# Three-layer graph convolution with residual and layer normalisation

A Trainium2 kernel in raw Bass, and a series of changes to it. Each change is traced through the code, then its result is given.

The kernel loads the edge list, turns it with PE transposes, counts node degrees with one-hot matmuls into `ps_d`, and derives `dinv`. The vector engine and ACT scale `xs` by `dinv`, and SP stores it to `table[0]`. In each of three phases the Pool engine gathers up to 18 slots of rows per window from `table[phase]` (for the first window of phase 0 from `x`), the vector engine builds the selection matrix `sel`, and PE sums the slots into `ps_acc`; in the first two phases ACT and PE then apply the weights and SP stores the next table. A matmul of `ones` with `counts` into `ps_T` yields the control values, such as `general_i` and `need_i`, on which the window path depends. Semaphores order all engines, and the last phase adds the residual and normalises.

## The inputs

The reference program's inputs, by name, type and shape:

~~~text
x: float32 [6250, 256]
src: int32 [100000]
dst: int32 [100000]
L0_gnn_W1: float32 [256, 512]
L0_gnn_b1: float32 [512]
L0_gnn_W2: float32 [512, 512]
L0_gnn_b2: float32 [512]
L0_gnn_W3: float32 [512, 256]
L0_gnn_b3: float32 [256]
~~~

## The kernel

This version passes the check below. Parts that the changes do not touch are left out, as marked.

~~~python
from contextlib import ExitStack
import concourse.bass as bass
from concourse import mybir
from concourse.alu_op_type import AluOpType as ALU
F32 = mybir.dt.float32
BF16 = mybir.dt.bfloat16
I32 = mybir.dt.int32
ACT = mybir.ActivationFunctionType
AX = mybir.AxisListType
P = 128
SLOTS = 18
FRONT = 9
GROUPS = [range(0, 1), range(1, 3), range(3, 6), range(6, 9), range(9, 12), range(12, 15), range(15, 18)]
SURE = 16
ORDER = [*range(0, SURE - 1), *range(SURE, SLOTS), SURE - 1]
HOT_DVE = 32
HOT_ACT = 4
HALF = 64
HOT = HOT_DVE + HOT_ACT
LAST_PLACES = [(1, 2, 4), (3, 5, 5), (5, 9, 12)]
BIG = 1 << 20
LN_EPS = 1e-5
def gnn_program(nc, x, src, dst, W1, b1, W2, b2, W3, b3, out):
    N, C = x.shape
    E = src.shape[0]
    HID = W1.shape[1]
    T = -(-N // P)
    LAST = N - (T - 1) * P
    CH = -(-E // P)
    RA = -(-CH // P)
    COLS = RA * P
    WHOLE = E // P
    REST = E - WHOLE * P
    SWEEP = -(-CH // SLOTS)
    HALVES = 2 * T
    LATE = (T - 1) * P
    KC, KH = C // P, HID // P
    WIDTH = [C, HID, C]
    HSTEPS = -(-CH // (2 * HOT))
    XG = 7
    XSTEPS = T // XG
    X_BY = [(0, 1), (0, 2), (1, 1), (0, 3), (1, 2), (0, 4), (1, 3)]
    assert len(X_BY) == XSTEPS
    assert SWEEP * SLOTS <= COLS and CH + SLOTS <= COLS and 2 * HSTEPS * HOT <= COLS
    assert XG * XSTEPS == T and 1 < REST and 0 < LAST < P
    ctx = ExitStack()
    with ctx:
        def sb(name, shape, dt=F32):
            return ctx.enter_context(nc.sbuf_tensor(name, shape, dt))
        def sem(name):
            return ctx.enter_context(nc.semaphore(name))
        table = [nc.dram_tensor(f"table{i}", (T * P, w), F32).ap() for i, w in enumerate(WIDTH)]
        places = nc.dram_tensor("places", (SLOTS, P), I32).ap()
        raw_src = sb("raw_src", [P, RA, P], I32)
        raw_dst = sb("raw_dst", [P, RA, P], I32)
        raw_next = sb("raw_next", [P, RA, P], I32)
        srcT = sb("srcT", [P, COLS], I32)
        dstT = sb("dstT", [P, COLS], I32)
# ... lines 59 to 71 left out
        hi_i = work[1][:, 0:COLS].bitcast(I32)
        viol = work[0][:, 0:COLS]
        before = work[0][:, COLS:COLS + (T + 1) * RA].rearrange("p (t a) -> p t a", a=RA)
        in_tile = work[1][:, 0:SLOTS * T].rearrange("p (k t) -> p k t", t=T)
        of_tile = work[1][:, SLOTS * T:2 * SLOTS * T].rearrange("p (k t) -> p k t", t=T)
        late_hot = work[1][:, 0:P * SLOTS // 2].bitcast(BF16).rearrange(
            "p (k j) -> p k j", j=P)
        first_hot = work[0][:, 0:P * SLOTS // 2].bitcast(BF16).rearrange(
            "p (k j) -> p k j", j=P)
        few = sb("few", [P, P], I32)
        ids = sb("ids", [P, T * P], I32)
        row_i = sb("row_i", [P, 1], I32)
# ... lines 84 to 92 left out
        root = sb("root", [P, T])
        dinv = sb("dinv", [P, T])
        place = sb("place", [SLOTS, P], I32)
        tile_i = sb("tile_i", [P, SLOTS], I32)
        src_dinv = sb("src_dinv", [P, SLOTS])
        ends = sb("ends", [P, RA])
        firsts = sb("firsts", [P, T + 1])
        counts = sb("counts", [P, T + 2])
        ctl = sb("ctl", [1, T + 2])
        moved = sb("moved", [1, T])
# ... lines 103 to 111 left out
        early_dst = sb("early_dst", [P, SLOTS], I32)
        late = sb("late", [P, P])
        w1 = sb("w1", [P, KC, HID])
        w2 = sb("w2", [P, KH, HID])
# ... lines 116 to 119 left out
        eps = sb("eps", [P, 1])
        xs = sb("xs", [P, T, C])
        idx = sb("idx", [P, SLOTS], I32)
        acc = sb("acc", [P, HID])
# ... lines 124 to 135 left out
        ps_acc = ctx.enter_context(nc.psum_tensor("ps_acc", [P, HID], F32))
        ps_T = ctx.enter_context(nc.psum_tensor("ps_T", [P, HID], F32))
        ps_h = ctx.enter_context(nc.psum_tensor("ps_h", [P, 512], F32))
        ps_o = ctx.enter_context(nc.psum_tensor("ps_o", [P, HID], F32))
        ps_e = [ctx.enter_context(nc.psum_tensor(f"ps_e{i}", [P, 512], F32)) for i in range(2)]
        ps_d = ctx.enter_context(nc.psum_tensor("ps_d", [P, 512], F32))
        ps_l = ctx.enter_context(nc.psum_tensor("ps_l", [P, 512], F32))
# ... lines 143 to 168 left out
        counts_done = sem("counts_done")
        counts_in = sem("counts_in")
        root_done = sem("root_done")
        control_done = sem("control_done")
# ... lines 173 to 181 left out
        late_made = sem("late_made")
        late_summed = sem("late_summed")
        x_scaled = [sem("x_scaled_v"), sem("x_scaled_a")]
        table0_out = sem("table0_out")
        pool_step = sem("pool_step")
        act_step = sem("act_step")
# ... lines 188 to 191 left out
        back_ready = sem("back_ready")
        landed = [sem(f"landed{g}") for g in range(len(GROUPS))]
        opened = sem("opened")
        front_used = sem("front_used")
# ... lines 196 to 216 left out
        def nth(phase, t):
            return phase * T + t
        def nth_window(phase, t, per, w):
            return (phase * T + t) * per + w
        @block.sync
        def _(sp):
            def edge_loads(to, of, shift, edges_in):
                cut = [(RA - 1) * P * P + shift, WHOLE * P + shift]
                q = WHOLE - (RA - 1) * P
                sp.dma_start(to[:, 0:RA - 1, :],
                             of[shift:cut[0]].rearrange("(a q p) -> q a p", q=P, p=P)).then_inc(edges_in, 16)
                sp.dma_start(to[0:q, RA - 1, :],
                             of[cut[0]:cut[1]].rearrange("(q p) -> q p", p=P)).then_inc(edges_in, 16)
                sp.dma_start(to[q:q + 1, RA - 1, 0:REST - shift],
                             of[cut[1]:E].rearrange("(q p) -> q p", q=1)).then_inc(edges_in, 16)
            sp.sem_inc(made_free, 1)
            sp.sem_inc(y3_free, 1)
            sp.wait_ge(cleared, 1)
            edge_loads(raw_dst, dst, 0, dst_in)
            sp.wait_ge(cleared, 2)
            edge_loads(raw_src, src, 0, src_in)
            sp.wait_ge(cleared, 3)
            edge_loads(raw_next, dst, 1, next_in)
            sp.wait_ge(cleared, 4)
            for g in range(XSTEPS):
                lo_t, hi_t = g * XG, (g + 1) * XG
                n = hi_t - lo_t - (g == XSTEPS - 1)
                sp.dma_start(xs[:, lo_t:lo_t + n, :],
                             x[lo_t * P:(lo_t + n) * P, :].rearrange("(t p) c -> p t c", p=P)).then_inc(x_in, 16)
            sp.dma_start(xs[0:LAST, T - 1, :], x[(T - 1) * P:N, :]).then_inc(x_in, 16)
            sp.wait_ge(place_done, 1)
            sp.dma_start(places[:, :], place[:, :]).then_inc(place_out, 16)
            sp.wait_ge(place_out, 16)
            sp.dma_start(src_wide, places.rearrange("(a k) p -> a k p", a=1).broadcast_to([P, SLOTS, P])).then_inc(wide_in, 16)
            for g in range(XSTEPS):
                by, nth_of = X_BY[g]
                sp.wait_ge(x_scaled[by], nth_of)
                sp.dma_start(table[0][g * XG * P:(g + 1) * XG * P, :].rearrange("(t p) c -> p t c", p=P),
                             xs[:, g * XG:(g + 1) * XG, :]).then_inc(table0_out, 16)
            def phases(per):
                for phase in range(3):
                    width = WIDTH[phase]
                    if phase == 0:
                        sp.wait_ge(table0_out, 16 * XSTEPS)
                    else:
                        sp.wait_ge(stored, 16 * T * phase)
                    def own_rows(t):
                        sp.wait_ge(acc_used, nth(phase, t) + 1)
                        sp.dma_start(acc[:, 0:width], table[phase][bass.ds(t * P, P), :]).then_inc(own_in, 16)
                    def store(t):
                        sp.wait_ge(made_ready, nth(phase, t) + 1)
                        w = WIDTH[phase + 1]
                        sp.dma_start(table[phase + 1][bass.ds(t * P, P), :], made[:, 0:w]).then_inc(stored, 16)
                        sp.wait_ge(stored, 16 * nth(phase, t) + 16)
                        sp.sem_inc(made_free, 1)
                    def residual(t, n):
                        if not isinstance(t, int) or t > 0:
                            sp.wait_ge(y_step, 2 * t - 1)
                        sp.dma_start(res[0:n, :], x[bass.ds(t * P, n), :]).then_inc(res_in, 16)
                    def result(t, n):
                        sp.wait_ge(y_ready, t + 1)
                        sp.dma_start(out[bass.ds(t * P, n), :], y3[0:n, :]).then_inc(y_stored, 16)
                        sp.wait_ge(y_stored, 16 * t + 16)
                        sp.sem_inc(y3_free, 1)
                    own_rows(0)
                    if phase < 2:
                        with sp.Fori(1, T) as t:
                            own_rows(t)
                            store(t - 1)
                        store(T - 1)
                    else:
                        residual(0, P)
                        with sp.Fori(1, T - 1) as t:
                            own_rows(t)
                            residual(t, P)
                            result(t - 1, P)
                        own_rows(T - 1)
                        residual(T - 1, LAST)
                        result(T - 2, P)
                        result(T - 1, LAST)
                sp.wait_ge(stored, 16 * 2 * T)
                sp.wait_ge(y_stored, 16 * T)
# ... lines 299 to 305 left out
        def _(pool):
            nc.gpsimd.iota(few[:, :], pattern=[[1, P]], base=0, channel_multiplier=0).then_inc(iota_done, 1)
            nc.gpsimd.iota(row_i[:, :], pattern=[[0, 1]], base=0, channel_multiplier=1).then_inc(iota_done, 1)
            pool.wait_ge(src_kept, 1)
            for k in range(SLOTS):
                g = next(i for i, s in enumerate(GROUPS) if k in s)
                pool.indirect_dma_start(
                    out=rows[:, k, 0:C], out_offset=None, in_=x[:, :],
                    in_offset=bass.IndirectOffsetOnAxis(ap=srcT[:, k:k + 1], axis=0)).then_inc(landed[g], 16)
            nc.gpsimd.iota(ids[:, :], pattern=[[1, T * P]], base=0, channel_multiplier=0).then_inc(iota_done, 1)
            pool.wait_ge(wide_in, 16)
            pool.wait_ge(ident_done, 1)
            nc.gpsimd.tensor_scalar(is_here, src_wide, row_f[:, 0:1], None, ALU.is_equal).then_inc(here_done, 1)
            def gather(phase, k, nodes=T * P):
                g = next(i for i, s in enumerate(GROUPS) if k in s)
                pool.indirect_dma_start(
                    out=rows[:, k, 0:WIDTH[phase]], out_offset=None, in_=table[phase][0:nodes, :],
                    in_offset=bass.IndirectOffsetOnAxis(ap=idx[:, k:k + 1], axis=0)).then_inc(landed[g], 16)
            def gather_if(need, phase, k, at_least):
                g = next(i for i, s in enumerate(GROUPS) if k in s)
                with pool.If(need >= at_least):
                    gather(phase, k)
                with pool.Else():
                    pool.inc_swdge_sem([landed[g]], [16])
            def window(phase, v, need, nodes=T * P):
                pool.wait_ge(front_idx, v + 1)
                pool.sem_inc(pool_step, 1)
                if need is None:
                    gather(phase, 0, nodes)
                else:
                    gather_if(need, phase, 0, SLOTS)
                for k in range(1, FRONT):
                    gather(phase, k, nodes)
                pool.wait_ge(back_idx, v + 1)
                pool.sem_inc(pool_step, 1)
                for k in range(FRONT, SLOTS):
                    if need is None or k < SURE:
                        gather(phase, k, nodes)
                    else:
                        gather_if(need, phase, k, k)
            def one_window():
                for phase in range(3):
                    if phase == 0:
                        pool.wait_ge(table0_out, 16 * XSTEPS)
                        pool.sem_inc(pool_step, 1)
                    else:
                        pool.wait_ge(stored, 16 * (T * phase - 1))
                        pool.sem_inc(pool_step, 1)
                        window(phase, nth(phase, 0), None, LATE)
                        pool.wait_ge(stored, 16 * T * phase)
                        pool.sem_inc(pool_step, 1)
                    with pool.Fori(1, T) as t:
                        need = pool.value_load(need_i[0:1, bass.ds(t, 1)], min_val=0, max_val=99)
                        window(phase, nth(phase, t), need)
            def sweeps():
                for phase in range(3):
                    if phase == 0:
                        pool.wait_ge(table0_out, 16 * XSTEPS)
                    else:
                        pool.wait_ge(stored, 16 * T * phase)
                    pool.sem_inc(pool_step, 1)
                    if phase == 0:
                        with pool.Fori(1, SWEEP) as w:
                            window(phase, w, None)
                    with pool.Fori(1 if phase == 0 else 0, T) as t:
                        with pool.Fori(0, SWEEP) as w:
                            window(phase, nth_window(phase, t, SWEEP, w), None)
            pool.wait_ge(control_done, 1)
            general = pool.value_load(general_i[0:1, 0:1], min_val=0, max_val=1)
            with pool.If(general == 0):
# ... lines 376 to 379 left out
        def _(v_):
            v = nc.vector
            done = [0]
            def step(ins):
                done[0] += 1
                ins.then_inc(dve, 1)
                v_.wait_ge(dve, done[0])
            v.memset(raw_dst[:, RA - 1, :], -1).then_inc(cleared, 1)
            v.memset(raw_src[:, RA - 1, :], 0).then_inc(cleared, 1)
            v.memset(raw_next[:, RA - 1, :], BIG).then_inc(cleared, 1)
            v.memset(xs[:, T - 1, :], 0.0).then_inc(cleared, 1)
            v.memset(ones[:, :], 1.0)
            v.memset(eps[:, :], LN_EPS)
            v.memset(zeros[:, :], 0.0).then_inc(ones_done, 1)
            v_.wait_ge(iota_done, 2)
            step(v.tensor_copy(row_f[:, :], row_i[:, :]))
            v.tensor_scalar(ident[:, :], few[:, :], row_f[:, 0:1], None, ALU.is_equal).then_inc(ident_done, 1)
            v.tensor_scalar(upper[:, :], few[0:HALF, :], float(HALF), row_f[0:HALF, 0:1], ALU.subtract, ALU.is_equal)
            step(v.tensor_copy(steps_f[:, :], few[:, :]))
            v.tensor_copy(steps[:, :, :], steps_f[:, 0:HALVES].unsqueeze(2).broadcast_to([P, HALVES, HOT_DVE])).then_inc(steps_done, 1)
            v_.wait_ge(dst_in, 16 * 3)
            v.tensor_copy(dst_f, raw_dst[:, :, :].rearrange("p a b -> p (a b)")).then_inc(dst_float, 1)
            for a in range(RA):
                v_.wait_ge(edge_turned, a + 1)
                v.tensor_copy(dstT[:, a * P:(a + 1) * P], ps_e[a % 2][:, 0:P]).then_inc(edge_kept, 1)
            v_.wait_ge(edge_kept, RA)
            v.tensor_scalar(lo_i, dstT[:, :], HALF - 1, None, ALU.bitwise_and).then_inc(split_i, 1)
            step(v.tensor_scalar(hi_i, dstT[:, :], HALF.bit_length() - 1, None, ALU.arith_shift_right))
            v.tensor_copy(hi[:, :], hi_i).then_inc(split_done, 1)
            v_.wait_ge(src_in, 16 * 3)
            v.tensor_scalar(place[:, :], raw_src[0:SLOTS, 0, :], P - 1, None, ALU.bitwise_and).then_inc(place_done, 1)
            v_.wait_ge(split_done, 2)
            v_.wait_ge(steps_done, 1)
            with v_.Fori(0, HSTEPS) as i:
                for b in range(2):
                    v_.wait_ge(hot_used, 2 * i + b + 1)
                    c0 = (2 * i + b) * HOT
                    v.tensor_tensor(hot_v[b][:, 0:HALF, :], steps[:, 0:HALF, :],
                                    lo[:, bass.ds(c0, HOT_DVE)].unsqueeze(1).broadcast_to([P, HALF, HOT_DVE]), ALU.is_equal)
                    v.tensor_tensor(hot_v[b][:, HALF:, :], steps[:, :, :],
                                    hi[:, bass.ds(c0, HOT_DVE)].unsqueeze(1).broadcast_to([P, HALVES, HOT_DVE]),
                                    ALU.is_equal).then_inc(hot_made_v, 1)
            v_.wait_ge(next_in, 16 * 3)
            v_.wait_ge(hot_used, 2 * HSTEPS + 1)
            v.tensor_scalar(firsts[:, :], few[:, 0:T + 1], float(P), None, ALU.mult)
            step(v.tensor_copy(ends[:, :], raw_next[:, :, P - 2]))
            step(v.tensor_tensor(before, ends[:, :].unsqueeze(1).broadcast_to([P, T + 1, RA]),
                                 firsts[:, :].unsqueeze(2).broadcast_to([P, T + 1, RA]), ALU.is_lt))
            step(v.tensor_reduce(counts[:, 0:T + 1], before, AX.X, ALU.add))
            step(v.tensor_tensor(viol, raw_dst[:, :, :].rearrange("p a b -> p (a b)"),
                                 raw_next[:, :, :].rearrange("p a b -> p (a b)"), ALU.is_gt))
            v.tensor_reduce(counts[:, T + 1:T + 2], viol, AX.X, ALU.add).then_inc(counts_in, 1)
            v_.wait_ge(deg_done, 1)
            v.tensor_scalar(deg[:, :, :], ps_d[0:HALF, 0:HALVES].rearrange("p (t h) -> p h t", h=2), 1.0, None,
                            ALU.add).then_inc(deg_done, 1)
            v_.wait_ge(root_done, 1)
            v.reciprocal(dinv[:, :], root[:, :]).then_inc(dinv_done, 1)
            v_.wait_ge(dinv_done, 1)
            v_.wait_ge(x_in, 16 * (XSTEPS + 1))
            for g in range(XSTEPS):
                if X_BY[g][0] == 0:
                    t0 = g * XG
                    v.tensor_tensor(xs[:, t0:t0 + XG, :], xs[:, t0:t0 + XG, :],
                                    dinv[:, t0:t0 + XG].unsqueeze(2).broadcast_to([P, XG, C]),
                                    ALU.mult).then_inc(x_scaled[0], 1)
            def prepare(n, t, base, part):
                if part == 0:
                    v_.wait_ge(front_used, n + 1)
                elif not isinstance(n, int) or n > 0:
                    v_.wait_ge(opened, n + 1)
                k = part * FRONT
                v.tensor_copy(idx[:, k:k + FRONT], srcT[:, bass.ds(base + k, FRONT)]).then_inc((front_idx, back_idx)[part], 1)
                v.tensor_tensor(sel[:, k:k + FRONT, :],
                                ids[:, bass.ds(t * P, P)].unsqueeze(1).broadcast_to([P, FRONT, P]),
                                dstT[:, bass.ds(base + k, FRONT)].unsqueeze(2).broadcast_to([P, FRONT, P]),
                                ALU.is_equal).then_inc((front_ready, back_ready)[part], 1)
            v.tensor_scalar(tile_i[:, :], srcT[:, 0:SLOTS], P.bit_length() - 1, None, ALU.arith_shift_right)
            step(v.memset(src_dinv[:, :], 0.0))
            step(v.tensor_tensor(in_tile, few[:, 0:T].unsqueeze(1).broadcast_to([P, SLOTS, T]),
                                 tile_i[:, :].unsqueeze(2).broadcast_to([P, SLOTS, T]), ALU.is_equal))
            v_.wait_ge(src_dinv_spread, 1)
            for part, ps in enumerate((ps_h, ps_o)):
                ks = slice(part * FRONT, part * FRONT + FRONT)
                ins = v.tensor_tensor(of_tile[:, ks, :], ps[:, 0:FRONT * T].rearrange("p (k t) -> p k t", t=T),
                                      in_tile[:, ks, :], ALU.mult)
            step(ins)
            v.tensor_reduce(src_dinv[:, :], of_tile, AX.X, ALU.add).then_inc(src_dinv_done, 1)
            v_.wait_ge(src_dinv_done, 1)
            for g, group in enumerate(GROUPS):
                if group[0] < FRONT:
                    v_.wait_ge(landed[g], 16 * len(group))
            v.tensor_tensor(rows[:, 0:FRONT, 0:C], rows[:, 0:FRONT, 0:C],
                            src_dinv[:, 0:FRONT].unsqueeze(2).broadcast_to([P, FRONT, C]), ALU.mult).then_inc(front_scaled, 1)
            v_.wait_ge(iota_done, 3)
            v_.wait_ge(src_kept, RA)
            v_.wait_ge(hot_used, 2 * HSTEPS + 2)
            prepare(0, 0, 0, 0)
            prepare(0, 0, 0, 1)
            v_.wait_ge(counts_done, 1)
            step(v.tensor_copy(ctl[:, :], ps_T[0:1, 0:T + 2]))
            step(v.tensor_tensor(moved[:, :], ctl[:, 1:T + 1], ctl[:, 0:T], ALU.subtract))
            v.tensor_scalar(odd[:, 0, :], moved[:, :], float(FRONT), None, ALU.is_lt)
            step(v.tensor_scalar(odd[:, 1, :], moved[:, :], float(SLOTS - 1), None, ALU.is_gt))
            step(v.tensor_reduce(bad[:, 0:1], odd[:, :, :].rearrange("p a b -> p (a b)"), AX.X, ALU.add))
            step(v.tensor_tensor(bad[:, 1:2], bad[:, 0:1], ctl[:, T + 1:T + 2], ALU.add))
            step(v.tensor_scalar(bad[:, 2:3], bad[:, 1:2], 0.0, None, ALU.is_gt))
            v.tensor_copy(general_i[:, :], bad[:, 2:3])
            v.tensor_copy(base_i[:, :], ctl[:, 0:T + 1])
            v.tensor_copy(need_i[:, 1:T], moved[:, 1:T])
            v.memset(need_i[:, 0:1], 99)
            v.tensor_copy(slot0_i[:, 1:T + 1], moved[:, :])
            v.memset(slot0_i[:, 0:1], 0).then_inc(control_done, 1)
            v_.wait_ge(control_done, 1)
            def early_and_late():
                v.tensor_tensor(late_hot, ids[:, LATE:LATE + P].unsqueeze(1).broadcast_to([P, SLOTS, P]),
                                srcT[:, 0:SLOTS].unsqueeze(2).broadcast_to([P, SLOTS, P]), ALU.is_equal)
                v.tensor_tensor(first_hot, few[:, :].unsqueeze(1).broadcast_to([P, SLOTS, P]),
                                dstT[:, 0:SLOTS].unsqueeze(2).broadcast_to([P, SLOTS, P]), ALU.is_equal).then_inc(late_made, 1)
                v.tensor_scalar(keep[:, :], srcT[:, 0:SLOTS], LATE, None, ALU.is_lt)
                step(v.tensor_scalar(above[:, 0, :], dstT[:, 0:SLOTS], 1, None, ALU.add))
                v.tensor_tensor(early_src[:, :], srcT[:, 0:SLOTS], keep[:, :], ALU.mult)
                step(v.tensor_tensor(above[:, 1, :], above[:, 0, :], keep[:, :], ALU.mult))
                step(v.tensor_scalar(early_dst[:, :], above[:, 1, :], 1, None, ALU.subtract))
            def prepare_early(n, part):
                if part == 0:
                    v_.wait_ge(front_used, n + 1)
                else:
                    v_.wait_ge(window_done, n)
                k = part * FRONT
                v.tensor_copy(idx[:, k:k + FRONT], early_src[:, k:k + FRONT]).then_inc((front_idx, back_idx)[part], 1)
                v.tensor_tensor(sel[:, k:k + FRONT, :], few[:, :].unsqueeze(1).broadcast_to([P, FRONT, P]),
                                early_dst[:, k:k + FRONT].unsqueeze(2).broadcast_to([P, FRONT, P]),
                                ALU.is_equal).then_inc((front_ready, back_ready)[part], 1)
            def take_sum(phase, n, tile, first):
                v_.wait_ge(window_done, n + 1)
                if first:
                    v_.wait_ge(own_in, 16 * (tile + 1))
                w = WIDTH[phase]
                v.tensor_tensor(acc[:, 0:w], ps_acc[:, 0:w], acc[:, 0:w], ALU.add).then_inc(sum_taken, 1)
            def finish(t, taken):
                v_.wait_ge(sum_taken, taken)
                v.scalar_tensor_tensor(y1[:, :], acc[:, 0:C], dinv[:, bass.ds(t, 1)], b3b[:, :], ALU.mult, ALU.add).then_inc(acc_used, 1)
                v_.wait_ge(acc_used, nth(2, t) + 2)
                v_.wait_ge(res_in, 16 * (t + 1))
                v.scalar_tensor_tensor(y2[:, :], y1[:, :], 0.0, res[:, :], ALU.max, ALU.add).then_inc(y_step, 1)
                v_.wait_ge(y_step, 2 * t + 1)
                v.bn_stats(stats[:, :], y2[:, :]).then_inc(y_step, 1)
# ... lines 527 to 532 left out
                v_.wait_ge(y3_free, t + 1)
                v.tensor_scalar(y3[:, :], y2[:, :], mv[:, 0:1], rstd[:, 0:1], ALU.subtract, ALU.mult).then_inc(y_ready, 1)
            def base_of(t):
                return v_.value_load(base_i[0:1, bass.ds(t, 1)], min_val=0, max_val=CH - 1)
            def one_window():
                def steady(phase, t):
                    n = nth(phase, t)
                    base = base_of(t)
                    prepare(n, t, base, 0)
                    take_sum(phase, n - 1, n - 1, True)
                    prepare(n, t, base, 1)
                    if phase == 2:
                        finish(t - 1, n + 1)
                for phase in range(3):
                    if phase == 0:
                        steady(phase, 1)
                        early_and_late()
                        steady(phase, 2)
                        v_.wait_ge(late_summed, 1)
                        v.tensor_copy(late[:, :], ps_l[:, 0:P])
                    with v_.Fori(3 if phase == 0 else 1, T) as t:
                        steady(phase, t)
                    n = nth(phase, T)
                    if phase < 2:
                        prepare_early(n, 0)
                    take_sum(phase, n - 1, n - 1, True)
                    if phase < 2:
                        prepare_early(n, 1)
                    if phase == 2:
                        finish(T - 1, n + 1)
            def sweeps():
                def tile_sweep(phase, t, prepared=False):
                    tile = nth(phase, t)
                    def one(w, first, prepared=False):
                        n = nth_window(phase, t, SWEEP, w)
                        if not prepared:
                            prepare(n, t, w * SLOTS, 0)
                            prepare(n, t, w * SLOTS, 1)
                        v_.wait_ge(sum_taken, n + 1)
                        take_sum(phase, n, tile, first)
                    one(0, True, prepared)
                    with v_.Fori(1, SWEEP) as w:
                        one(w, False)
                    if phase == 2:
                        finish(t, (tile + 1) * SWEEP + 1)
                tile_sweep(0, 0, True)
                for phase in range(3):
                    with v_.Fori(1 if phase == 0 else 0, T) as t:
                        tile_sweep(phase, t)
# ... lines 582 to 587 left out
        def _(act):
# ... lines 589 to 591 left out
            nc.scalar.activation(lo[:, :], lo_i, ACT.Copy).then_inc(split_done, 1)
            act.wait_ge(next_in, 16 * 3)
            act.dma_start(w1[:, :, :], W1.rearrange("(k p) n -> p k n", p=P)).then_inc(weights_in, 16)
            act.dma_start(w2[:, :, :], W2.rearrange("(k p) n -> p k n", p=P)).then_inc(weights_in, 16)
            act.dma_start(w3[:, :, :], W3.rearrange("(k p) n -> p k n", p=P)).then_inc(weights_in, 16)
            act.dma_start(b3b[:, :], b3.rearrange("(a c) -> a c", a=1).broadcast_to([P, C])).then_inc(weights_in, 16)
            with nc.allow_non_contiguous_dma(reason="two bias vectors, one value to a partition"):
                act.dma_start(b1T[:, :], b1.rearrange("(m p) -> p m", p=P)).then_inc(weights_in, 16)
# ... lines 600 to 609 left out
                    for c in range(HOT_ACT):
                        nc.scalar.activation(away[:, b, c, 0:HALF], steps_f[:, 0:HALF], ACT.Abs, bias=lo[:, bass.ds(c0 + c, 1)], scale=-1.0)
                        last = nc.scalar.activation(away[:, b, c, HALF:], steps_f[:, 0:HALVES], ACT.Abs,
                                                    bias=hi[:, bass.ds(c0 + c, 1)], scale=-1.0)
                    last.then_inc(away_done, 1)
                    act.wait_ge(away_done, 2 * i + b + 1)
                    nc.scalar.activation(hot_a[b][:, :, :], away[:, b, :, :], ACT.Relu, bias=ones[:, 0:1],
                                         scale=-1.0).then_inc(hot_made_a, 1)
            act.wait_ge(deg_done, 3)
            nc.scalar.activation(root[:, :], ps_l[:, 0:T], ACT.Sqrt).then_inc(root_done, 1)
            act.wait_ge(dinv_done, 1)
            act.wait_ge(x_in, 16 * (XSTEPS + 1))
            for g in range(XSTEPS):
                if X_BY[g][0] == 1:
                    for t in range(g * XG, (g + 1) * XG):
                        ins = nc.scalar.activation(xs[:, t, :], xs[:, t, :], ACT.Copy, scale=dinv[:, t:t + 1])
                    ins.then_inc(x_scaled[1], 1)
            for a in range(1, RA):
                act.wait_ge(src_turned, a + 1)
                nc.scalar.activation(srcT[:, a * P:(a + 1) * P], ps_e[a % 2][:, 0:P], ACT.Copy).then_inc(src_kept, 1)
            act.wait_ge(src_dinv_done, 1)
            for k in range(FRONT, SLOTS):
                for g, group in enumerate(GROUPS):
                    if k == group[0]:
                        act.wait_ge(landed[g], 16 * len(group))
                ins = nc.scalar.activation(rows[:, k, 0:C], rows[:, k, 0:C], ACT.Copy, scale=src_dinv[:, k:k + 1])
            ins.then_inc(back_scaled, 1)
            act.sem_inc(acc_used, 1)
            act.wait_ge(weights_in, 16 * 6)
            def scale(phase, t, per):
                n = nth(phase, t)
                w = WIDTH[phase]
                act.wait_ge(sum_taken, (n + 1) * per + 1)
                act.sem_inc(act_step, 1)
                nc.scalar.activation(agg[:, 0:w], acc[:, 0:w], ACT.Copy, scale=dinv[:, bass.ds(t, 1)]).then_inc(agg_ready, 1)
                act.wait_ge(agg_ready, n + 1)
                act.sem_inc(acc_used, 1)
            def relu_T(ps, bias, m):
                nc.scalar.activation(hT[:, m * P:(m + 1) * P], ps, ACT.Relu,
                                     bias=bias[:, m:m + 1]).then_inc(hT_ready, 1)
            def tile(phase, t, per):
# ... lines 651 to 665 left out
                act.sem_inc(act_step, 1)
                nc.scalar.activation(made[:, 0:w], ps_o[:, 0:w], ACT.Copy, scale=dinv[:, bass.ds(t, 1)]).then_inc(made_ready, 1)
            def deviation(t):
                act.wait_ge(var_ready, 2 * t + 1)
                nc.scalar.activation(sd[:, :], mv[:, 1:2], ACT.Sqrt, bias=eps[:, 0:1]).then_inc(sd_ready, 1)
            def phases(per):
                for phase in range(2):
                    with act.Fori(0, T) as t:
                        tile(phase, t, per)
                with act.Fori(0, T) as t:
                    deviation(t)
# ... lines 677 to 683 left out
        def _(pe):
# ... lines 685 to 689 left out
            def turn_edges(of, floated, turned_, kept, blocks):
                pe.wait_ge(floated, 1)
                for a in blocks:
                    if a >= 2:
                        pe.wait_ge(kept, a - 1)
                    nc.tensor.transpose(ps_e[a % 2][:, 0:P], of[:, a * P:(a + 1) * P], ident[:, :]).then_inc(turned_, 1)
            turn_edges(dst_f, dst_float, edge_turned, edge_kept, range(RA))
            pe.wait_ge(edge_kept, RA)
            turn_edges(src_f, src_float, src_turned, src_kept, range(1))
            pe.wait_ge(ones_done, 1)
            mm(ps_d[0:HALF, 0:HALVES], zeros[:, 0:HALF], zeros[:, 0:HALVES], start=True, stop=False, skip_group_check=True)
            with pe.Fori(0, HSTEPS) as i:
                for b in range(2):
                    n = 2 * i + b + 1
                    def add(place, tile):
                        return mm(ps_d[0:HALF, 0:HALVES], place, tile, start=False, stop=False, skip_group_check=True)
                    pe.wait_ge(hot_made_v, n)
                    for c in range(HOT_DVE):
                        add(hot_v[b][:, 0:HALF, c], hot_v[b][:, HALF:, c])
                    pe.wait_ge(hot_made_a, n)
                    for c in range(HOT_ACT):
# ... lines 711 to 715 left out
            mm(ps_l[:, 0:T], ident[0:HALF, :], deg[:, 0, :], start=True, stop=False)
            mm(ps_l[:, 0:T], upper[:, :], deg[:, 1, :], start=False, stop=True).then_inc(deg_done, 1)
            pe.wait_ge(here_done, 1)
            pe.wait_ge(dinv_done, 1)
# ... lines 720 to 723 left out
            turn_edges(src_f, src_float, src_turned, src_kept, range(1, RA))
            pe.wait_ge(counts_in, 1)
            mm(ps_T[:, 0:T + 2], ones[:, :], counts[:, :], start=True, stop=True).then_inc(counts_done, 1)
            def slots(phase, n, ks, first, need=None):
                w = WIDTH[phase]
                for k in ks:
                    for g, s in enumerate(GROUPS):
                        if k == next(o for o in ORDER if o in s):
                            pe.wait_ge(landed[g], 16 * len(s) * (n + 1))
                    if k == 0:
                        pe.wait_ge(front_ready, n + 1)
# ... lines 735 to 749 left out
            def turn(phase, t):
                n = nth(phase, t)
                pe.wait_ge(agg_ready, n + 1)
                for m in range(WIDTH[phase] // P):
                    ins = nc.tensor.transpose(ps_T[:, m * P:(m + 1) * P], agg[:, m * P:(m + 1) * P], ident[:, :])
                ins.then_inc(turned, 1)
            def hidden(t):
                pe.wait_ge(aggT_ready, t + 1)
                for m in range(KH):
                    for k in range(KC):
                        ins = mm(hidden_banks[m], w1[:, k, m * P:(m + 1) * P], aggT[:, k * P:(k + 1) * P],
                                 start=(k == 0), stop=(k == KC - 1))
                    ins.then_inc(h_done, 1)
            def product(phase, t):
                n = nth(phase, t)
                w = WIDTH[phase + 1]
                wt = w2 if phase == 0 else w3
                for m in range(KH):
                    pe.wait_ge(hT_ready, KH * n + m + 1)
                    ins = mm(ps_o[:, 0:w], hT[:, m * P:(m + 1) * P], wt[:, m, :], start=(m == 0), stop=(m == KH - 1))
                ins.then_inc(o_done, 1)
            def one_window():
                for phase in range(3):
                    def first_rows(t):
                        at = pe.value_load(slot0_i[0:1, bass.ds(t, 1)], min_val=0, max_val=SLOTS - 1)
                        return rows[:, bass.ds(at, 1), 0:WIDTH[phase]].rearrange("p a w -> p (a w)")
                    def steady(t, places):
                        n = nth(phase, t)
                        need = pe.value_load(need_i[0:1, bass.ds(t, 1)], min_val=0, max_val=99)
                        at_turn, at_hidden, at_product = places
                        slots(phase, n, ORDER[0:at_turn], first_rows(t))
                        if phase < 2:
                            turn(phase, t - 1)
                        slots(phase, n, ORDER[at_turn:at_hidden], None, need)
                        if phase == 0:
                            hidden(t - 1)
                        slots(phase, n, ORDER[at_hidden:at_product], None, need)
                        if phase < 2:
                            product(phase, t - 1)
                        slots(phase, n, ORDER[at_product:], None, need)
                    if phase > 0:
                        n = nth(phase, 0)
                        slots(phase, n, ORDER[:-1], rows[:, 0, 0:WIDTH[phase]])
                        pe.wait_ge(made_ready, n)
                        mm(ps_acc[:, 0:WIDTH[phase]], late[:, :], made[:, 0:WIDTH[phase]], start=False, stop=False)
                        slots(phase, n, ORDER[-1:], None)
                    if phase == 0:
                        steady(1, (5, 9, 12))
                        pe.wait_ge(late_made, 1)
                        for k in range(SLOTS):
                            ins = mm(ps_l[:, 0:P], late_hot[:, k, :], first_hot[:, k, :], start=(k == 0), stop=(k == SLOTS - 1))
                        ins.then_inc(late_summed, 1)
                        steady(2, (5, 9, 12))
                    with pe.Fori(3 if phase == 0 else 1, T - 1) as t:
                        steady(t, (5, 9, SLOTS if phase == 1 else 12))
                    steady(T - 1, LAST_PLACES[phase])
                    if phase < 2:
                        turn(phase, T - 1)
                        if phase == 0:
                            hidden(T - 1)
                        product(phase, T - 1)
            def sweeps():
                def rest(phase, t, w0):
                    with pe.Fori(w0, SWEEP) as w:
                        slots(phase, nth_window(phase, t, SWEEP, w), ORDER, rows[:, 0, 0:WIDTH[phase]])
                    if phase < 2:
                        turn(phase, t)
                        if phase == 0:
                            hidden(t)
                        product(phase, t)
                rest(0, 0, 1)
                for phase in range(3):
                    with pe.Fori(1 if phase == 0 else 0, T) as t:
                        rest(phase, t, 0)
# ... lines 824 to 833 left out
_INS = ['x', 'src', 'dst', 'L0_gnn_W1', 'L0_gnn_b1', 'L0_gnn_W2', 'L0_gnn_b2', 'L0_gnn_W3', 'L0_gnn_b3']
def kernel(**inputs):
# ... lines 836 to 841 left out
    for name in _INS:
        a = _np.ascontiguousarray(inputs[name])
        arrays[f"in_{name}_dram"] = a
        args.append(nc.dram_tensor(f"in_{name}_dram", a.shape, _mybir.dt.from_np(a.dtype), kind="ExternalInput").ap())
    out = nc.dram_tensor("out_0_dram", inputs["x"].shape, _mybir.dt.float32, kind="ExternalOutput").ap()
# ... lines 847 to 850 left out
~~~

## The check

Each version is built for the chip and then run in the instruction-level simulator with its race detector on. The run must end, and the outputs must be finite and agree with the reference within bounds. A version can fail by a data race (a PSUM bank conflict among them), a semaphore race, a deadlock, NaN or inf, wrong values, a read of memory that it has not written, or a refusal by the build. The simulator fills memory that was never written with NaN and refuses most reads of bytes that still belong to an earlier tile.

## Change 1, to the kernel above

~~~diff
--- before.py
+++ after.py
@@ -475,6 +475,15 @@
             v_.wait_ge(hot_used, 2 * HSTEPS + 2)
             prepare(0, 0, 0, 0)
             prepare(0, 0, 0, 1)
+            v_.wait_ge(next_in, 16 * 3)
+            v.tensor_scalar(firsts[:, :], few[:, 0:T + 1], float(P), None, ALU.mult)
+            step(v.tensor_copy(ends[:, :], raw_next[:, :, P - 2]))
+            step(v.tensor_tensor(before, ends[:, :].unsqueeze(1).broadcast_to([P, T + 1, RA]),
+                                 firsts[:, :].unsqueeze(2).broadcast_to([P, T + 1, RA]), ALU.is_lt))
+            step(v.tensor_reduce(counts[:, 0:T + 1], before, AX.X, ALU.add))
+            step(v.tensor_tensor(viol, raw_dst[:, :, :].rearrange("p a b -> p (a b)"),
+                                 raw_next[:, :, :].rearrange("p a b -> p (a b)"), ALU.is_gt))
+            v.tensor_reduce(counts[:, T + 1:T + 2], viol, AX.X, ALU.add).then_inc(counts_in, 1)
             v_.wait_ge(counts_done, 1)
             step(v.tensor_copy(ctl[:, :], ps_T[0:1, 0:T + 2]))
             step(v.tensor_tensor(moved[:, :], ctl[:, 1:T + 1], ctl[:, 0:T], ALU.subtract))
@@ -500,6 +509,8 @@
                 v.tensor_tensor(early_src[:, :], srcT[:, 0:SLOTS], keep[:, :], ALU.mult)
                 step(v.tensor_tensor(above[:, 1, :], above[:, 0, :], keep[:, :], ALU.mult))
                 step(v.tensor_scalar(early_dst[:, :], above[:, 1, :], 1, None, ALU.subtract))
+                v_.wait_ge(late_summed, 1)
+                v.tensor_copy(late[:, :], ps_l[:, 0:P])
             def prepare_early(n, part):
                 if part == 0:
                     v_.wait_ge(front_used, n + 1)
~~~

The change adds, after the two `prepare(0, 0, 0, ...)` calls, a second copy of the instructions that fill `counts` and increment `counts_in`, and adds a wait on `late_summed` and a copy into `late` at the end of `early_and_late`. Two things are to be checked: whether the matmul into `ps_T` finishes reading `counts` before any later write of it, and whether `late_summed` can arrive before the vector engine runs `steady(phase, 2)`.

The first copy ends with `v.tensor_reduce(counts[:, T + 1:T + 2], viol, AX.X, ALU.add).then_inc(counts_in, 1)`, and that one increment satisfies `pe.wait_ge(counts_in, 1)`. PE may then read all 51 columns of `counts`. The vector engine meanwhile passes `v_.wait_ge(src_kept, RA)`, which rests on the transposes that PE issues just ahead of its `counts_in` wait. The matmul is the next PE instruction. Only `v_.wait_ge(counts_done, 1)` observes that matmul, and it stands below the whole second copy. The repeated `step(v.tensor_reduce(counts[:, 0:T + 1], before, AX.X, ALU.add))` can therefore write columns 0 to 49 while PE reads them, which is a data race. The same operations on the same inputs give equal numbers, so a chip would keep its sum; the check demands the order anyway.

`late_summed` closes no circle. PE raises it after `steady(1, (5, 9, 12))` and `late_made`. The vector engine issues both parts of `prepare` for that window in `steady(phase, 1)`, and raises `late_made` above the new wait.

Verdict: it fails with a data race.

Result: the version failed with a data race.

~~~text
RaceCondition: Single-core race (core 0)
WRITE(counts) without proper synchronization with prior op READ(counts) which is PE instruction #829, but this WRITE is only synchronized with PE instructions through #828.
Prior Instruction I-2450 :  PE Matmult wait:S[counts_in]>=1 out=[dt.float32@ps_T_set:[[512, 128], [1, 51]]] in=[dt.float32@counts_set:[[51, 128], [1, 51]], dt.float32@ones_set:[[128, 128], [1, 128]]] start_tensor_calc=True stop_tensor_calc=True tile_size=(128, 128) tile_position=(0, 0)  update:S[counts_done]++1
Current Instruction I-1317 : DVE TensorReduce wait:S[dve]>=12 out=[dt.float32@counts_set:[[51, 128], [1, 50]]] in=[dt.float32@work0_set+896:[[2592, 128], [7, 50], [1, 7]]] op=AluOpType.add axis=AxisListType.X  update:S[dve]++1
~~~

## Change 2, to the kernel above

~~~diff
--- before.py
+++ after.py
@@ -39,8 +39,9 @@
     HSTEPS = -(-CH // (2 * HOT))
     XG = 7
     XSTEPS = T // XG
-    X_BY = [(0, 1), (0, 2), (1, 1), (0, 3), (1, 2), (0, 4), (1, 3)]
-    assert len(X_BY) == XSTEPS
+    X_SCALE = [(0, 3, 0, 1), (3, 7, 0, 2), (7, 14, 0, 3), (14, 21, 1, 1), (21, 28, 0, 4), (28, 35, 1, 2),
+               (35, 42, 0, 5), (42, 49, 1, 3)]
+    assert X_SCALE[-1][1] == T
     assert SWEEP * SLOTS <= COLS and CH + SLOTS <= COLS and 2 * HSTEPS * HOT <= COLS
     assert XG * XSTEPS == T and 1 < REST and 0 < LAST < P
     ctx = ExitStack()
@@ -248,16 +249,15 @@
             sp.dma_start(places[:, :], place[:, :]).then_inc(place_out, 16)
             sp.wait_ge(place_out, 16)
             sp.dma_start(src_wide, places.rearrange("(a k) p -> a k p", a=1).broadcast_to([P, SLOTS, P])).then_inc(wide_in, 16)
-            for g in range(XSTEPS):
-                by, nth_of = X_BY[g]
+            for t0, t1, by, nth_of in X_SCALE:
                 sp.wait_ge(x_scaled[by], nth_of)
-                sp.dma_start(table[0][g * XG * P:(g + 1) * XG * P, :].rearrange("(t p) c -> p t c", p=P),
-                             xs[:, g * XG:(g + 1) * XG, :]).then_inc(table0_out, 16)
+                sp.dma_start(table[0][t0 * P:t1 * P, :].rearrange("(t p) c -> p t c", p=P),
+                             xs[:, t0:t1, :]).then_inc(table0_out, 16)
             def phases(per):
                 for phase in range(3):
                     width = WIDTH[phase]
                     if phase == 0:
-                        sp.wait_ge(table0_out, 16 * XSTEPS)
+                        sp.wait_ge(table0_out, 16 * len(X_SCALE))
                     else:
                         sp.wait_ge(stored, 16 * T * phase)
                     def own_rows(t):
@@ -346,7 +346,7 @@
             def one_window():
                 for phase in range(3):
                     if phase == 0:
-                        pool.wait_ge(table0_out, 16 * XSTEPS)
+                        pool.wait_ge(table0_out, 16 * len(X_SCALE))
                         pool.sem_inc(pool_step, 1)
                     else:
                         pool.wait_ge(stored, 16 * (T * phase - 1))
@@ -436,11 +436,10 @@
             v.reciprocal(dinv[:, :], root[:, :]).then_inc(dinv_done, 1)
             v_.wait_ge(dinv_done, 1)
             v_.wait_ge(x_in, 16 * (XSTEPS + 1))
-            for g in range(XSTEPS):
-                if X_BY[g][0] == 0:
-                    t0 = g * XG
-                    v.tensor_tensor(xs[:, t0:t0 + XG, :], xs[:, t0:t0 + XG, :],
-                                    dinv[:, t0:t0 + XG].unsqueeze(2).broadcast_to([P, XG, C]),
+            for t0, t1, by, _ in X_SCALE:
+                if by == 0:
+                    v.tensor_tensor(xs[:, t0:t1, :], xs[:, t0:t1, :],
+                                    dinv[:, t0:t1].unsqueeze(2).broadcast_to([P, t1 - t0, C]),
                                     ALU.mult).then_inc(x_scaled[0], 1)
             def prepare(n, t, base, part):
                 if part == 0:
@@ -453,6 +452,9 @@
                                 ids[:, bass.ds(t * P, P)].unsqueeze(1).broadcast_to([P, FRONT, P]),
                                 dstT[:, bass.ds(base + k, FRONT)].unsqueeze(2).broadcast_to([P, FRONT, P]),
                                 ALU.is_equal).then_inc((front_ready, back_ready)[part], 1)
+            step(v.tensor_tensor(viol, raw_dst[:, :, :].rearrange("p a b -> p (a b)"),
+                                 raw_next[:, :, :].rearrange("p a b -> p (a b)"), ALU.is_gt))
+            v.tensor_reduce(counts[:, T + 1:T + 2], viol, AX.X, ALU.add).then_inc(counts_in, 1)
             v.tensor_scalar(tile_i[:, :], srcT[:, 0:SLOTS], P.bit_length() - 1, None, ALU.arith_shift_right)
             step(v.memset(src_dinv[:, :], 0.0))
             step(v.tensor_tensor(in_tile, few[:, 0:T].unsqueeze(1).broadcast_to([P, SLOTS, T]),
@@ -619,9 +621,9 @@
             nc.scalar.activation(root[:, :], ps_l[:, 0:T], ACT.Sqrt).then_inc(root_done, 1)
             act.wait_ge(dinv_done, 1)
             act.wait_ge(x_in, 16 * (XSTEPS + 1))
-            for g in range(XSTEPS):
-                if X_BY[g][0] == 1:
-                    for t in range(g * XG, (g + 1) * XG):
+            for t0, t1, by, _ in X_SCALE:
+                if by == 1:
+                    for t in range(t0, t1):
                         ins = nc.scalar.activation(xs[:, t, :], xs[:, t, :], ACT.Copy, scale=dinv[:, t:t + 1])
                     ins.then_inc(x_scaled[1], 1)
             for a in range(1, RA):
~~~

The change replaces `X_BY` with eight ranges in `X_SCALE`, which drive the scaling of `xs` and its stores, and adds a second compare-and-reduce into `counts[:, T + 1:T + 2]` after the scaling. Two things are to be checked: whether each `table0_out` wait ahead of a `table[0]` gather covers every store, and whether no write of `counts` can overlap the matmul that `counts_in` admits.

Eight stores add 16 each, so `table0_out` ends at 128. SP's `phases` and the Pool engine's `one_window` wait for `16 * len(X_SCALE)`, which is 128. The Pool engine's `sweeps` still waits for `16 * XSTEPS`, 112, and so does not cover every store. That is one fault, but it lies behind `pool.wait_ge(control_done, 1)`. The vector engine raises `control_done` below `v_.wait_ge(counts_done, 1)`, hence after the matmul into `ps_T`, so a fault at that matmul is met first.

`counts_in` now has two increments: one from the original reduce of `viol`, one from the reduce added behind the scaling. `pe.wait_ge(counts_in, 1)` passes on the first. The other vector event PE has waited for just before is `dinv_done`, the reciprocal. Behind the reciprocal come five scalings of `xs`, the second compare and the second reduce into `counts[:, T + 1:T + 2]`.

The matmul reads all 51 columns of `counts`, column 50 included, with nothing placing that last write before or after it. This is a data race. The second compare yields equal numbers, so a chip's sum would not change, yet the check requires the order.

Verdict: it fails with a data race.

Result: the version failed with a data race.

~~~text
RaceCondition: Single-core race (core 0)
READ(counts) without proper synchronization with prior op WRITE(counts) which is DVE instruction #83, but this READ is only synchronized with DVE instructions through #76.
Prior Instruction I-1292 : DVE TensorReduce wait:S[dve]>=8 out=[dt.float32@counts_set+50:[[51, 128], [1, 1]]] in=[dt.float32@work0_set:[[2592, 128], [1, 896]]] op=AluOpType.add axis=AxisListType.X  update:S[counts_in]++1
Current Instruction I-2443 :  PE Matmult wait:S[counts_in]>=1 out=[dt.float32@ps_T_set:[[512, 128], [1, 51]]] in=[dt.float32@counts_set:[[51, 128], [1, 51]], dt.float32@ones_set:[[128, 128], [1, 128]]] start_tensor_calc=True stop_tensor_calc=True tile_size=(128, 128) tile_position=(0, 0)  update:S[counts_done]++1
~~~

## Change 3, to the kernel above

~~~diff
--- before.py
+++ after.py
@@ -39,8 +39,9 @@
     HSTEPS = -(-CH // (2 * HOT))
     XG = 7
     XSTEPS = T // XG
-    X_BY = [(0, 1), (0, 2), (1, 1), (0, 3), (1, 2), (0, 4), (1, 3)]
-    assert len(X_BY) == XSTEPS
+    X_SCALE = [(0, 3, 0, 1), (3, 7, 0, 2), (7, 14, 0, 3), (14, 21, 1, 1), (21, 28, 0, 4), (28, 35, 1, 2),
+               (35, 42, 0, 5), (42, 49, 1, 3)]
+    assert X_SCALE[-1][1] == T
     assert SWEEP * SLOTS <= COLS and CH + SLOTS <= COLS and 2 * HSTEPS * HOT <= COLS
     assert XG * XSTEPS == T and 1 < REST and 0 < LAST < P
     ctx = ExitStack()
@@ -248,16 +249,15 @@
             sp.dma_start(places[:, :], place[:, :]).then_inc(place_out, 16)
             sp.wait_ge(place_out, 16)
             sp.dma_start(src_wide, places.rearrange("(a k) p -> a k p", a=1).broadcast_to([P, SLOTS, P])).then_inc(wide_in, 16)
-            for g in range(XSTEPS):
-                by, nth_of = X_BY[g]
+            for t0, t1, by, nth_of in X_SCALE:
                 sp.wait_ge(x_scaled[by], nth_of)
-                sp.dma_start(table[0][g * XG * P:(g + 1) * XG * P, :].rearrange("(t p) c -> p t c", p=P),
-                             xs[:, g * XG:(g + 1) * XG, :]).then_inc(table0_out, 16)
+                sp.dma_start(table[0][t0 * P:t1 * P, :].rearrange("(t p) c -> p t c", p=P),
+                             xs[:, t0:t1, :]).then_inc(table0_out, 16)
             def phases(per):
                 for phase in range(3):
                     width = WIDTH[phase]
                     if phase == 0:
-                        sp.wait_ge(table0_out, 16 * XSTEPS)
+                        sp.wait_ge(table0_out, 16 * len(X_SCALE))
                     else:
                         sp.wait_ge(stored, 16 * T * phase)
                     def own_rows(t):
@@ -346,7 +346,7 @@
             def one_window():
                 for phase in range(3):
                     if phase == 0:
-                        pool.wait_ge(table0_out, 16 * XSTEPS)
+                        pool.wait_ge(table0_out, 16 * len(X_SCALE))
                         pool.sem_inc(pool_step, 1)
                     else:
                         pool.wait_ge(stored, 16 * (T * phase - 1))
@@ -360,7 +360,7 @@
             def sweeps():
                 for phase in range(3):
                     if phase == 0:
-                        pool.wait_ge(table0_out, 16 * XSTEPS)
+                        pool.wait_ge(table0_out, 16 * len(X_SCALE))
                     else:
                         pool.wait_ge(stored, 16 * T * phase)
                     pool.sem_inc(pool_step, 1)
@@ -426,9 +426,6 @@
             step(v.tensor_tensor(before, ends[:, :].unsqueeze(1).broadcast_to([P, T + 1, RA]),
                                  firsts[:, :].unsqueeze(2).broadcast_to([P, T + 1, RA]), ALU.is_lt))
             step(v.tensor_reduce(counts[:, 0:T + 1], before, AX.X, ALU.add))
-            step(v.tensor_tensor(viol, raw_dst[:, :, :].rearrange("p a b -> p (a b)"),
-                                 raw_next[:, :, :].rearrange("p a b -> p (a b)"), ALU.is_gt))
-            v.tensor_reduce(counts[:, T + 1:T + 2], viol, AX.X, ALU.add).then_inc(counts_in, 1)
             v_.wait_ge(deg_done, 1)
             v.tensor_scalar(deg[:, :, :], ps_d[0:HALF, 0:HALVES].rearrange("p (t h) -> p h t", h=2), 1.0, None,
                             ALU.add).then_inc(deg_done, 1)
@@ -436,11 +433,10 @@
             v.reciprocal(dinv[:, :], root[:, :]).then_inc(dinv_done, 1)
             v_.wait_ge(dinv_done, 1)
             v_.wait_ge(x_in, 16 * (XSTEPS + 1))
-            for g in range(XSTEPS):
-                if X_BY[g][0] == 0:
-                    t0 = g * XG
-                    v.tensor_tensor(xs[:, t0:t0 + XG, :], xs[:, t0:t0 + XG, :],
-                                    dinv[:, t0:t0 + XG].unsqueeze(2).broadcast_to([P, XG, C]),
+            for t0, t1, by, _ in X_SCALE:
+                if by == 0:
+                    v.tensor_tensor(xs[:, t0:t1, :], xs[:, t0:t1, :],
+                                    dinv[:, t0:t1].unsqueeze(2).broadcast_to([P, t1 - t0, C]),
                                     ALU.mult).then_inc(x_scaled[0], 1)
             def prepare(n, t, base, part):
                 if part == 0:
@@ -453,6 +449,9 @@
                                 ids[:, bass.ds(t * P, P)].unsqueeze(1).broadcast_to([P, FRONT, P]),
                                 dstT[:, bass.ds(base + k, FRONT)].unsqueeze(2).broadcast_to([P, FRONT, P]),
                                 ALU.is_equal).then_inc((front_ready, back_ready)[part], 1)
+            step(v.tensor_tensor(viol, raw_dst[:, :, :].rearrange("p a b -> p (a b)"),
+                                 raw_next[:, :, :].rearrange("p a b -> p (a b)"), ALU.is_gt))
+            v.tensor_reduce(counts[:, T + 1:T + 2], viol, AX.X, ALU.add).then_inc(counts_in, 1)
             v.tensor_scalar(tile_i[:, :], srcT[:, 0:SLOTS], P.bit_length() - 1, None, ALU.arith_shift_right)
             step(v.memset(src_dinv[:, :], 0.0))
             step(v.tensor_tensor(in_tile, few[:, 0:T].unsqueeze(1).broadcast_to([P, SLOTS, T]),
@@ -619,9 +618,9 @@
             nc.scalar.activation(root[:, :], ps_l[:, 0:T], ACT.Sqrt).then_inc(root_done, 1)
             act.wait_ge(dinv_done, 1)
             act.wait_ge(x_in, 16 * (XSTEPS + 1))
-            for g in range(XSTEPS):
-                if X_BY[g][0] == 1:
-                    for t in range(g * XG, (g + 1) * XG):
+            for t0, t1, by, _ in X_SCALE:
+                if by == 1:
+                    for t in range(t0, t1):
                         ins = nc.scalar.activation(xs[:, t, :], xs[:, t, :], ACT.Copy, scale=dinv[:, t:t + 1])
                     ins.then_inc(x_scaled[1], 1)
             for a in range(1, RA):
~~~

The change replaces `X_BY` with eight ranges in `X_SCALE` for scaling and storing `xs`, and moves the `viol` compare and its reduce, with the `counts_in` increment, behind the vector engine's scaling. Two things are to be checked: whether the `x_scaled` and `table0_out` waits match the eight ranges everywhere, and whether `viol` has its part of `work[0]` to itself at the new place until the reduce has read it.

The eight ranges of `X_SCALE` join end to end from 0 to 49. Five carry `by` 0 with counts 1 to 5, and the vector engine increments `x_scaled[0]` once per range in that order. Three carry `by` 1 with counts 1 to 3, and ACT increments `x_scaled[1]` on the last activation of each range. Each store thus waits for its own range. Eight stores of 16 make 128, and all three waits, in `phases`, `one_window` and `sweeps`, ask for `16 * len(X_SCALE)`, 128, so each covers every store.

`viol` is `work[0][:, 0:COLS]`, the first `COLS` columns. `before` starts at column `COLS`, and its reduce is finished inside a `step`. The wait `v_.wait_ge(hot_used, 2 * HSTEPS + 1)` still precedes the compare, and `in_tile` and `of_tile` lie in `work[1]`. The `step` completes the compare before the reduce reads it.

`first_hot` overlaps `viol`, but the vector engine writes it below `v_.wait_ge(counts_done, 1)`. That needs the matmul, which needs `counts_in`, the reduce's own increment. The other columns of `counts` were finished in an earlier `step`, so the matmul reads complete data.

Verdict: it passes the check.

Result: the version passed the check.

## Change 4, on top of change 3

~~~diff
--- before.py
+++ after.py
@@ -346,7 +346,7 @@
             def one_window():
                 for phase in range(3):
                     if phase == 0:
-                        pool.wait_ge(table0_out, 16 * len(X_SCALE))
+                        pool.wait_ge(table0_out, 16 * XSTEPS)
                         pool.sem_inc(pool_step, 1)
                     else:
                         pool.wait_ge(stored, 16 * (T * phase - 1))
~~~

The change sets the `table0_out` wait in the Pool engine's `one_window` to `16 * XSTEPS`, while the stores of `xs` still follow the eight ranges of `X_SCALE`. Two things are to be checked: whether that wait guarantees that every store into `table[0]` has landed, and whether the later waits on `front_idx` and `back_idx` leave no gather unordered against those stores.

SP issues eight stores, each adding 16 to `table0_out`, for 128 in all. Between them SP waits only on `x_scaled`, so several can be in flight. `16 * XSTEPS` is 112, the worth of seven stores. The Trainium skill's page on DMA says that the engines of one DMA post their increments independently and that completion is not FIFO per issuing engine. The count 112 can come from the first seven stores, from the last seven, or from parts of all eight. The wait in `one_window` names no definite set of stores, which is a semaphore race.

`back_idx` does carry an order. The back half of `prepare` for window 1 follows `take_sum`, which waits for `own_in`, and SP starts that load behind its own wait for 128. `front_idx` carries none: the front half of `prepare` stands ahead of `take_sum`.

The Pool engine can therefore pass `pool.wait_ge(front_idx, v + 1)` and gather slots 1 to 8 from all of `table[0]`. Rows 5376 to 6271, the eighth store's, may still be unwritten, so a chip could read stale rows as well.

Verdict: it fails with a semaphore race.

Result: the version failed with a semaphore race.

~~~text
SemaphoreRace: Pool (I-467) waits for semaphore $141 table0_out >= 112, which can be met by SP (I-80) (incremented it to 16), SP (I-82) (incremented it to 32), SP (I-84) (incremented it to 48), SP (I-86) (incremented it to 64), SP (I-88) (incremented it to 80), SP (I-90) (incremented it to 96), SP (I-92) (incremented it to 112) and also by SP (I-82) (incremented it to 32), SP (I-84) (incremented it to 48), SP (I-86) (incremented it to 64), SP (I-88) (incremented it to 80), SP (I-90) (incremented it to 96), SP (I-92) (incremented it to 112), SP (I-94) (incremented it to 128): on hardware the wait may pass after either.
~~~

## Change 5, on top of change 3

~~~diff
--- before.py
+++ after.py
@@ -449,9 +449,6 @@
                                 ids[:, bass.ds(t * P, P)].unsqueeze(1).broadcast_to([P, FRONT, P]),
                                 dstT[:, bass.ds(base + k, FRONT)].unsqueeze(2).broadcast_to([P, FRONT, P]),
                                 ALU.is_equal).then_inc((front_ready, back_ready)[part], 1)
-            step(v.tensor_tensor(viol, raw_dst[:, :, :].rearrange("p a b -> p (a b)"),
-                                 raw_next[:, :, :].rearrange("p a b -> p (a b)"), ALU.is_gt))
-            v.tensor_reduce(counts[:, T + 1:T + 2], viol, AX.X, ALU.add).then_inc(counts_in, 1)
             v.tensor_scalar(tile_i[:, :], srcT[:, 0:SLOTS], P.bit_length() - 1, None, ALU.arith_shift_right)
             step(v.memset(src_dinv[:, :], 0.0))
             step(v.tensor_tensor(in_tile, few[:, 0:T].unsqueeze(1).broadcast_to([P, SLOTS, T]),
@@ -474,6 +471,15 @@
             v_.wait_ge(hot_used, 2 * HSTEPS + 2)
             prepare(0, 0, 0, 0)
             prepare(0, 0, 0, 1)
+            v_.wait_ge(next_in, 16 * 3)
+            v.tensor_scalar(firsts[:, :], few[:, 0:T + 1], float(P), None, ALU.mult)
+            step(v.tensor_copy(ends[:, :], raw_next[:, :, P - 2]))
+            step(v.tensor_tensor(before, ends[:, :].unsqueeze(1).broadcast_to([P, T + 1, RA]),
+                                 firsts[:, :].unsqueeze(2).broadcast_to([P, T + 1, RA]), ALU.is_lt))
+            step(v.tensor_reduce(counts[:, 0:T + 1], before, AX.X, ALU.add))
+            step(v.tensor_tensor(viol, raw_dst[:, :, :].rearrange("p a b -> p (a b)"),
+                                 raw_next[:, :, :].rearrange("p a b -> p (a b)"), ALU.is_gt))
+            v.tensor_reduce(counts[:, T + 1:T + 2], viol, AX.X, ALU.add).then_inc(counts_in, 1)
             v_.wait_ge(counts_done, 1)
             step(v.tensor_copy(ctl[:, :], ps_T[0:1, 0:T + 2]))
             step(v.tensor_tensor(moved[:, :], ctl[:, 1:T + 1], ctl[:, 0:T], ALU.subtract))
@@ -499,6 +505,8 @@
                 v.tensor_tensor(early_src[:, :], srcT[:, 0:SLOTS], keep[:, :], ALU.mult)
                 step(v.tensor_tensor(above[:, 1, :], above[:, 0, :], keep[:, :], ALU.mult))
                 step(v.tensor_scalar(early_dst[:, :], above[:, 1, :], 1, None, ALU.subtract))
+                v_.wait_ge(late_summed, 1)
+                v.tensor_copy(late[:, :], ps_l[:, 0:P])
             def prepare_early(n, part):
                 if part == 0:
                     v_.wait_ge(front_used, n + 1)
~~~

The change moves the `viol` compare, its reduce and the `counts_in` increment behind the two `prepare(0, 0, 0, ...)` calls, computes `firsts`, `ends`, `before` and `counts` again there, and copies `ps_l` into `late` at the end of `early_and_late`. Two things are to be checked: whether every write of `counts` precedes the matmul into `ps_T`, and whether `late_summed` can arrive before the vector engine's `steady(phase, 2)`.

`counts[:, 0:T + 1]` is reduced twice, once at its old place and once behind the two `prepare` calls, each time inside a `step` that waits for completion. `counts[:, T + 1:T + 2]` is reduced once, last, and that instruction alone increments `counts_in`. `pe.wait_ge(counts_in, 1)` thus follows all three writes. The vector engine's next wait, `v_.wait_ge(counts_done, 1)`, follows the matmul. `v_.wait_ge(src_kept, RA)`, now ahead of the increment, rests on transposes that PE issues before it waits for `counts_in`, so that pair forms no circle. `viol` takes the first `COLS` columns of `work[0]` and `before` the `(T + 1) * RA` columns behind them, and `first_hot` is written only after `counts_done`.

PE raises `late_summed` after `steady(1, (5, 9, 12))`, `pe.wait_ge(late_made, 1)` and 18 matmuls; its `steady(2, (5, 9, 12))` comes later. The vector engine issues both halves of `prepare` for window 1, and `take_sum` for window 0, in `steady(phase, 1)`. `late_made` is raised inside `early_and_late` above the new wait. The increment therefore needs nothing from the vector engine's `steady(phase, 2)`, and both copies into `late` read the finished sum.

Verdict: it passes the check.

Result: the version passed the check.
